# Graph message passing with typed edges, GRU update, residual add, normalisation

A Trainium2 kernel in raw Bass, and a series of changes to it. Each change is traced through the code, then its result is given.

The edges are split at rank `T0 * P`. For the first `T0` tiles, TensorE builds counts of source by destination in `psb` from one-hot matrices, multiplies them with `x` held as three bf16 terms in `xs`, and VectorE adds the result into `den`. For the other tiles, GpSimd gathers rows of `x` into the `RING` slots of `xg`, TensorE sums each group of four tiles with one-hot matmuls into `psg`, and VectorE adds that window into the circular buffer `ring` at a base taken from `gbI`. As destinations are completed, blocks of 256 nodes pass through the message product, the GRU gates, the residual add and the row normalisation. VectorE, TensorE and ScalarE follow the list `ITEMS`, and all engines are ordered by counted semaphores; `flag`, a count of violated bounds, selects between this path and a slow edge-by-edge path.

## The inputs

The reference program's inputs, by name, type and shape:

~~~text
x: float32 [12500, 128]
src: int32 [200000]
dst: int32 [200000]
edge_type_9: int32 [200000]
L0_gnn_W_msg: float32 [128, 128]
L0_gnn_b_msg: float32 [128]
L0_gnn_edge_embed: float32 [9, 128]
L0_gnn_W_ih: float32 [384, 128]
L0_gnn_W_hh: float32 [384, 128]
L0_gnn_b_ih: float32 [384]
L0_gnn_b_hh: float32 [384]
~~~

## The kernel

This version passes the check below.

~~~python
import math
import concourse.bass as bass
from concourse import mybir
from contextlib import ExitStack
N, H, E, NT = 12500, 128, 200000, 9
P = 128
G = 4
TILES = 1564
T0 = 492
NG = TILES - T0
GROUPS = NG // G
EP = TILES * P
W = 96
D = 15
NB = 3
DB = D // NB
HI = 98
TAIL = N - (HI - 1) * P
BC = DB * HI
RING = 34
KB = 3
ROUNDS = TILES // RING
GP = 384
DP = 512
BN = 256
LOW0 = 4 * BN
CB0 = 6
DCAP = BN * CB0
R = 15 * BN
NBLK = (N + BN - 1) // BN
ACC = N + 100
DUMP = N
EPS = 1e-5
MARGIN = 130.0
PARTS = 4
XC = 14
XH = HI // XC
LEAD = 5
REST = 14
AHEAD = 3
STEPS = (2, 3)
SHIFT = 3
DW = DCAP + D + 1
XS = 3 * HI * H // 2
F32 = mybir.dt.float32
BF16 = mybir.dt.bfloat16
F16 = mybir.dt.float16
I32 = mybir.dt.int32
U16 = mybir.dt.uint16
ALU = mybir.AluOpType
ACT = mybir.ActivationFunctionType
AX = mybir.AxisListType.X
ET = mybir.EngineType
def place(rank):
    return N * (rank / E) ** 2
def width(g):
    r = min(E, T0 * P + 512 * (g + 1))
    nodes = 512 * 2.0 * N * r / (E * E)
    return min(W, 4 * math.ceil((nodes + 7.0 * math.sqrt(512.0) * nodes / 512 + 4) / 4))
def dense_groups():
    out, t = [], 0
    while t < T0:
        best = 1
        for k in (2, 3, 4, 5, 6, 8, 12, 16):
            r = (t + k) * P
            per_node = E * E / (2.0 * N * r)
            if place(r) - place(t * P) + 5.5 * math.sqrt(P * k) / per_node + 1 <= D - 1:
                best = k
        best = min(best, T0 - t)
        out.append((t, best))
        t += best
    while len(out) % 4:
        i = max(range(len(out)), key=lambda j: out[j][1])
        t, k = out[i]
        out[i:i + 1] = [(t, k - k // 2), (t + k - k // 2, k // 2)]
    return out
DG = dense_groups()
QUADS = len(DG) // 4
def runs():
    out = []
    for j, (t, k) in enumerate(DG):
        if out and out[-1][2] == k:
            out[-1][3] += 1
        else:
            out.append([j, t, k, 1])
    return out
STAGES = ("hh", "ms", "ih", "rz", "t2", "th", "yt", "turn", "bn", "sd", "ln")
SLOTS = (("hh", "ms"), ("ih", "rz"), ("t2", "th", "zero"), ("yt",), ("turn",), ("bn", "sd"), ("ln",))
def dense_units():
    units = []
    for q in range(QUADS + 1):
        for s in range(4):
            if q < QUADS:
                t, k = DG[4 * q + s]
                units += [(0.75, ("B", 4 * q + s, e)) for e in range(t, t + k)]
            if q:
                units.append((2.2, ("F", q - 1, s)))
        if q:
            units.append((0.0, ("A", q - 1)))
    return units
def schedule():
    units = dense_units()
    total = sum(w for w, _ in units)
    items, lb, ub, low, clear = [], [], [], LOW0, LOW0 + 4 * BN
    blocks = list(range(CB0, NBLK))
    done, spent, active, late = 0, 0.0, [], None
    def step(more):
        nonlocal done, low, clear
        out = []
        for a in list(active):
            slot = a.pop(0)
            for it in slot:
                if it[0] == "zero":
                    clear = max(clear, BN * (it[2] + 1) + R)
            out += slot
            if not a:
                active.remove(a)
        if late is None:
            free = not active
        else:
            free = len(active) < 2 and (not active or len(SLOTS) - len(active[-1]) >= SHIFT - 1)
        if free and blocks:
            b = blocks[0]
            if b < CB0 or more:
                blocks.pop(0)
                slots = [[(s, done, b) for s in slot if s != "zero" or b >= CB0] for slot in SLOTS]
                if b >= CB0:
                    low = BN * (b + 1)
                    if b == CB0:
                        slots[0].insert(0, ("merge",))
                    elif (BN * b - LOW0) % R == 0:
                        slots[0].insert(0, ("wrap", b))
                done += 1
                active.append(slots)
        return out
    for g in range(GROUPS):
        lb.append(float(low))
        ub.append(float(clear - W))
        top = place(min(E, T0 * P + 512 * (g + 1)))
        assert top + MARGIN < clear - W
        chunks = [[("G", g)]]
        if g == 0:
            chunks.append([("dzero",)])
        if 2 * g <= XC:
            xi = [("X", c, k) for c, k in ((2 * g - 2, 1), (2 * g, 0), (2 * g - 1, 1), (2 * g + 1, 0))
                  if 0 <= c < XC]
            chunks += [[it] for it in xi]
        if 4 <= 4 + g < R // BN:
            chunks.append([("clear", 4 + g)])
            clear = LOW0 + BN * (5 + g)
        while units and g >= LEAD and spent <= total * (g - LEAD) / (GROUPS - REST - LEAD):
            w, u = units.pop(0)
            spent += w
            chunks.append([u])
        if not units and late is None and low > DCAP:
            late = done
            blocks = list(range(CB0)) + blocks
        n = STEPS[late is not None]
        for c in range(n):
            ready = blocks and (top - MARGIN >= BN * (blocks[0] + 1) or g == GROUPS - 1)
            chunks[(len(chunks) * c) // n].extend(step(ready))
        for c in chunks:
            items += c
    assert not units and late is not None
    while active or blocks:
        items += step(True)
    return items, lb, ub, late
ITEMS, LB, UB, LATE = schedule()
WG = [width(g) for g in range(GROUPS)]
ORDER = [it[2] for it in ITEMS if it[0] == "hh"]
def updates_before():
    n, out = 0, {}
    for it in ITEMS:
        out[it] = n
        n += {"G": 1, "A": 8, "zero": 1, "clear": 1, "dzero": 1, "merge": 2, "wrap": 2}.get(it[0], 0)
    return out
BEFORE = updates_before()
def wing(i, slow):
    return 0 if slow or i < LATE else (i - LATE + 1) % 2
def before(i, slow):
    j = i - 1
    while j >= 0 and wing(j, slow) != wing(i, slow):
        j -= 1
    return j + 1
def gnn_kernel(nc, x, xT, srcT, dstT, dstG, dstD, dstE, typT, low, wmT, bmsg, emb, wihT, whhT, bih, bhh, out):
    ctx = ExitStack()
    with ctx:
        def sb(name, shape, dt=F32):
            return ctx.enter_context(nc.sbuf_tensor(name, shape, dt))
        def pb(name, shape):
            return ctx.enter_context(nc.psum_tensor(name, shape, F32))
        def sem(name):
            return ctx.enter_context(nc.semaphore(name))
        mem = sb("mem", [P, XS + 2 * (R + W) + 2 * DW])
        xs = mem[:, 0:XS].bitcast(BF16).rearrange("p (c h f) -> p c h f", c=3, h=HI)
        ring = mem[:, XS:XS + 2 * (R + W)].rearrange("p (a n) -> p a n", a=2)
        den = mem[:, XS + 2 * (R + W):XS + 2 * (R + W) + 2 * DW].rearrange("p (a n) -> p a n", a=2)
        whole = mem[:, 0:2 * ACC].rearrange("p (a n) -> p a n", a=2)
        bbufs = sb("bbufs", [P, 2, HI * 4 * D], F16)
        Bb = [bbufs[:, k, :].rearrange("p (h d) -> p h d", h=HI) for k in range(2)]
        bbuf = bbufs[:, :, :].rearrange("p a n -> p (a n)").bitcast(F32)
        x1 = bbuf[:, HI * 2 * D:HI * 2 * D + 2 * XH * H].rearrange("p (c h f) -> p c h f", c=2, h=XH)
        gI = bbuf[:, 0:1536].bitcast(I32).rearrange("p (j e) -> p j e", j=3)
        dstI = bbuf[:, 1536:1536 + TILES].bitcast(I32)
        typI = bbuf[:, 3100:3100 + TILES].bitcast(I32)
        hiI = bbuf[:, 4664:4664 + T0].bitcast(I32)
        loI = bbuf[:, 4664 + T0:4664 + 2 * T0].bitcast(I32)
        idx = sb("idx", [P, TILES], I32)
        rel = sb("rel", [P, GROUPS, G], F16)
        key = sb("key", [P, T0], F16)
        lo = sb("lo", [P, T0], F16)
        dre = sb("dre", [P, T0], F16)
        typ = sb("typ", [P, TILES], F16)
        gbI = sb("gbI", [1, GROUPS], I32)
        dbI = sb("dbI", [1, len(DG)], I32)
        chk = bbuf[0:1, 0:GROUPS]
        vi = sb("vi", [1, 8])
        flag = sb("flag", [1, 1], I32)
        dbase = sb("dbase", [P, len(DG)])
        dmax = sb("dmax", [1, len(DG)])
        iota = sb("iota", [P, D * HI], F16)
        iotaF = sb("iotaF", [P, W])
        ident = sb("ident", [P, P])
        xg = sb("xg", [P, RING, H])
        ohs = sb("ohs", [P, AHEAD, G * W])
        lbF = ohs[0:1, :, :].rearrange("p a w -> p (a w)")[:, 0:3 * GROUPS].rearrange("p (a g) -> p a g", a=3)
        tohb = sb("tohb", [P, AHEAD, G, NT], BF16)
        ohk = sb("ohk", [P, KB, D * HI], BF16)
        ohl = sb("ohl", [P, KB, P], BF16)
        ohd = sb("ohd", [P, 2, 4, D], BF16)
        tohd = sb("tohd", [P, 2, 4, NT], BF16)
        tohs = sb("tohs", [P, NT])
        spare = sb("spare", [P, 1])
        mm = sb("mm", [P, 2, 3])
        md = sb("md", [P, 2, 4])
        cb = sb("cb", [NT, 2, 4 * D])
        wm = sb("wm", [P, H])
        em = sb("em", [NT, H])
        bmb = sb("bmb", [NT, H])
        wih = sb("wih", [P, 3 * H])
        whh = sb("whh", [P, 3 * H])
        bi = sb("bi", [P, 3])
        bh = sb("bh", [P, 3])
        bs = sb("bs", [P, 2])
        eps = sb("eps", [P, 1])
        xb = sb("xb", [P, 2, BN])
        arena = sb("arena", [P, 8 * BN])
        x2 = arena[:, 0:2 * XH * H].rearrange("p (c h f) -> p c h f", c=2, h=XH)
        temps = [arena[:, 0:6 * BN], mem[:, 0:6 * BN]]
        rzs = [a[:, 0:2 * BN].rearrange("p (a n) -> p a n", a=2) for a in temps]
        tns = [a[:, 2 * BN:5 * BN].rearrange("p (a n) -> p a n", a=3) for a in temps]
        yTs = [a[:, 5 * BN:6 * BN] for a in temps]
        yo = arena[:, 6 * BN:8 * BN].rearrange("p (a s h) -> p a s h", a=2, s=2)
        gm = arena[:, 0:2 * GP].rearrange("p (a g) -> p a g", a=2)
        dm = arena[:, 768:768 + 2 * DP].rearrange("p (a g) -> p a g", a=2)
        dI = mem[:, 0:512].bitcast(I32).rearrange("p (j e) -> p j e", j=4)
        st = sb("st", [P, 2, 6])
        mv = sb("mv", [P, 2, 2])
        rs = sb("rs", [P, 2])
        sd = sb("sd", [P, 2])
        g_d = nc.dram_tensor("g_scratch", (2 * GP,), F32, kind="Internal").ap()
        d_d = nc.dram_tensor("d_scratch", (2 * DP,), F32, kind="Internal").ap()
        psb = pb("psb", [P, NB, 512])
        psf = pb("psf", [P, 512])
        psg = pb("psg", [P, 512])
        pA = pb("pA", [P, 512])
        pB = pb("pB", [P, 512])
        pC = pb("pC", [P, 512])
        banks = [(pA[:, :], pB[:, :], pC[:, :]), (psb[:, 0, :], psb[:, 1, :], psb[:, 2, :])]
        g2 = psg[:, 0:2 * W].rearrange("p (a w) -> p a w", a=2)
        g2s = psg[:, 0:2 * P].rearrange("p (a w) -> p a w", a=2)
        names = ("s_idx s_gl s_dl s_dt s_tl s_lb s_w s_io s_id s_d s_mg s_md s_sg s_sd2 s_bg s_bd2 s_fl "
                 "s_used s_oh s_grp s_acc s_ok  s_kd s_bd s_eb s_fd s_toh s_tr s_sl s_main "
                 "s_pm s_ms s_hh s_pg s_rz s_t2 s_n s_y s_pt s_mv s_sd s_ln s_xb s_xc s_xe s_xl").split()
        S = {n: sem(n) for n in names}
        s_g = [sem(f"s_g{i}") for i in range(RING)]
        s_xd = [sem(f"s_xd{i}") for i in range(2)]
        s_x = [sem(f"s_x{i}") for i in range(2)]
        s_o = [sem(f"s_o{i}") for i in range(2)]
        def onehots(g):
            w = WG[g]
            f = ohs[:, g % AHEAD, 0:G * w]
            halves = f.bitcast(BF16).rearrange("p (g w k) -> p g w k", g=G, k=2)
            return f.rearrange("p (g w) -> p g w", g=G), halves[:, :, :, 1]
        def size(b):
            n = min(BN, N - b * BN)
            return b * BN, n, n // 2
        def read_flag(engine):
            return nc.values_load(flag[0:1, 0:1], engines=[engine], min_val=0, max_val=4 * GP,
                                  skip_runtime_bounds_check_because="a count of violated conditions")
        def store(sp, i):
            n0, n, q = size(ORDER[i])
            sp.wait_ge(S["s_ln"], i + 1)
            sp.dma_start(out[n0:n0 + n, :].rearrange("(p s) h -> p (s h)", s=2),
                         yo[0:q, i % 2, :, :].rearrange("p s h -> p (s h)")).then_inc(s_o[i % 2], 16)
        block = ctx.enter_context(nc.Block())
        @block.sync
        def _(sp):
            sp.dma_start(gI[:, :, :], dstG).then_inc(S["s_gl"], 16)
            sp.dma_start(dstI, dstT).then_inc(S["s_dt"], 16)
            sp.dma_start(typI, typT).then_inc(S["s_tl"], 16)
            sp.dma_start(lbF, low.rearrange("o (a g) -> o a g", a=3)).then_inc(S["s_lb"], 16)
            sp.wait_ge(S["s_mg"], 1)
            sp.dma_start(g_d.rearrange("(a p j) -> p a j", a=2, j=3), mm[:, :, :]).then_inc(S["s_sg"], 16)
            sp.wait_ge(S["s_sg"], 16)
            sp.dma_start(gm.rearrange("p a g -> p (a g)"), g_d.partition_broadcast(P)).then_inc(S["s_bg"], 16)
            sp.wait_ge(S["s_md"], 1)
            sp.dma_start(d_d.rearrange("(a p j) -> p a j", a=2, j=4), md[:, :, :]).then_inc(S["s_sd2"], 16)
            sp.wait_ge(S["s_sd2"], 16)
            sp.dma_start(dm.rearrange("p a g -> p (a g)"), d_d.partition_broadcast(P)).then_inc(S["s_bd2"], 16)
            sp.wait_ge(S["s_fl"], 1)
            bad = read_flag(ET.SP)
            with sp.If(bad == 0):
                for c in range(XC):
                    if c >= 2:
                        sp.wait_ge(S["s_xb"], c - 1)
                    h0 = c * XH
                    h1 = min(h0 + XH, HI - 1)
                    sp.dma_start(x1[:, c % 2, 0:h1 - h0, :],
                                 x[h0 * P:h1 * P, :].rearrange("(h p) f -> p h f", p=P)).then_inc(s_xd[c % 2], 16)
                sp.dma_start(x1[0:TAIL, (XC - 1) % 2, XH - 1, :], x[(HI - 1) * P:N, :]).then_inc(s_xd[(XC - 1) % 2], 16)
            for i, b in enumerate(ORDER):
                n0, n, q = size(b)
                if i >= 2:
                    sp.wait_ge(S["s_y"], i - 1)
                sp.dma_start(xb[:, i % 2, 0:n], xT[:, n0:n0 + n]).then_inc(s_x[i % 2], 16)
                if i >= 2:
                    store(sp, i - 2)
            for i in range(NBLK - 2, NBLK):
                store(sp, i)
            for j in range(2):
                sp.wait_ge(s_o[j], 16 * len(ORDER[j::2]))
        @block.gpsimd
        def _(pool):
            pool.iota(iota[:, :], [[1, D * HI]], base=0, channel_multiplier=0,
                      allow_small_or_imprecise_dtypes=True).then_inc(S["s_io"], 1)
            pool.iota(iotaF[:, :], [[1, W]], base=0, channel_multiplier=0,
                      allow_small_or_imprecise_dtypes=True).then_inc(S["s_io"], 1)
            pool.memset(ident[:, :], 0.0).then_inc(S["s_id"], 1)
            pool.wait_ge(S["s_id"], 1)
            pool.affine_select(out=ident[:, :], in_=ident[:, :], compare_op=ALU.not_equal, fill=1.0,
                               base=0, pattern=[[-1, P]], channel_multiplier=1).then_inc(S["s_id"], 1)
            pool.wait_ge(S["s_idx"], 16)
            def gather(p):
                if p >= RING:
                    pool.wait_ge(S["s_used"], p - RING + 1)
                pool.indirect_dma_start(
                    out=xg[:, p % RING, :], out_offset=None, in_=x,
                    in_offset=bass.IndirectOffsetOnAxis(ap=idx[:, p:p + 1], axis=0),
                ).then_inc(s_g[p % RING], 16)
            for p in range(NG):
                gather(p)
            pool.wait_ge(S["s_fl"], 1)
            bad = read_flag(ET.Pool)
            with pool.If(bad > 0):
                for p in range(NG, TILES):
                    gather(p)
        @block.vector
        def _(v):
            cnt = [0]
            def link(ins):
                cnt[0] += 1
                ins.then_inc(S["s_d"], 1)
                v.wait_ge(S["s_d"], cnt[0])
            def more(ins):
                cnt[0] += 1
                ins.then_inc(S["s_d"], 1)
            def settle():
                v.wait_ge(S["s_d"], cnt[0])
            v.wait_ge(S["s_gl"], 16)
            v.tensor_reduce(mm[:, 0, :], gI, AX, ALU.min)
            v.tensor_reduce(mm[:, 1, :], gI, AX, ALU.max).then_inc(S["s_mg"], 1)
            v.wait_ge(S["s_dl"], 16)
            v.tensor_reduce(md[:, 0, :], dI, AX, ALU.min)
            v.tensor_reduce(md[:, 1, :], dI, AX, ALU.max).then_inc(S["s_md"], 1)
            more(v.memset(vi[:, :], 0.0))
            v.wait_ge(S["s_tl"], 16)
            more(v.tensor_copy(typ[:, :], typI))
            v.wait_ge(S["s_dt"], 16)
            v.wait_ge(S["s_bg"], 16)
            more(v.tensor_tensor(rel[:, :, :], dstI[:, 0:NG].rearrange("p (g t) -> p g t", t=G),
                                 gm[:, 0, 0:GROUPS].unsqueeze(2).to_broadcast([P, GROUPS, G]), ALU.subtract))
            more(v.memset(ring[:, :, 0:4 * BN], 0.0))
            more(v.memset(ring[:, :, R:R + W], 0.0))
            more(v.memset(psg[:, 0:2 * W], 0.0))
            more(v.memset(eps[:, :], EPS))
            settle()
            v.wait_ge(S["s_lb"], 16)
            g0 = gm[0:1, 0, 0:GROUPS]
            link(v.tensor_tensor(chk, gm[0:1, 1, 0:GROUPS], g0, ALU.subtract))
            link(v.tensor_tensor(chk, chk, lbF[:, 2, :], ALU.is_ge))
            link(v.tensor_reduce(vi[:, 0:1], chk, AX, ALU.add))
            link(v.tensor_tensor(chk, lbF[:, 0, :], g0, ALU.is_gt))
            link(v.tensor_reduce(vi[:, 1:2], chk, AX, ALU.add))
            link(v.tensor_tensor(chk, lbF[:, 1, :], g0, ALU.is_lt))
            link(v.tensor_reduce(vi[:, 2:3], chk, AX, ALU.add))
            for _ in range(2):
                link(v.tensor_scalar(chk, g0, float(LOW0 + R), float(R), ALU.is_ge, ALU.mult))
                link(v.tensor_tensor(g0, g0, chk, ALU.subtract))
            more(v.tensor_scalar(gbI[:, :], g0, float(LOW0), None, ALU.subtract))
            v.wait_ge(S["s_bd2"], 16)
            v.wait_ge(S["s_idx"], 16)
            for j, t, k, n in runs():
                more(v.tensor_reduce(dbase[:, j:j + n],
                                     dm[:, 0, t:t + n * k].rearrange("p (n k) -> p n k", k=k), AX, ALU.min))
                more(v.tensor_reduce(dmax[:, j:j + n],
                                     dm[0:1, 1, t:t + n * k].rearrange("p (n k) -> p n k", k=k), AX, ALU.max))
            more(v.tensor_scalar(hiI, idx[:, NG:TILES], 7, None, ALU.arith_shift_right))
            more(v.tensor_scalar(loI, idx[:, NG:TILES], P - 1, None, ALU.bitwise_and))
            settle()
            more(v.tensor_copy(lo[:, :], loI))
            more(v.tensor_copy(dbI[:, :], dbase[0:1, :]))
            for j, t, k, n in runs():
                more(v.tensor_tensor(dre[:, t:t + n * k].rearrange("p (n k) -> p n k", k=k),
                                     dstI[:, NG + t:NG + t + n * k].rearrange("p (n k) -> p n k", k=k),
                                     dbase[:, j:j + n].unsqueeze(2).to_broadcast([P, n, k]), ALU.subtract))
            settle()
            more(v.scalar_tensor_tensor(out=key[:, :], in0=dre[:, :], scalar=float(HI), in1=hiI,
                                        op0=ALU.mult, op1=ALU.add))
            nd = len(DG)
            link(v.tensor_scalar(chk[:, 0:nd], dmax[:, :], float(DCAP), None, ALU.is_ge))
            link(v.tensor_reduce(vi[:, 3:4], chk[:, 0:nd], AX, ALU.add))
            link(v.tensor_tensor(chk[:, 0:nd], dmax[:, :], dbase[0:1, :], ALU.subtract))
            link(v.tensor_scalar(chk[:, 0:nd], chk[:, 0:nd], float(D), None, ALU.is_ge))
            link(v.tensor_reduce(vi[:, 4:5], chk[:, 0:nd], AX, ALU.add))
            link(v.tensor_reduce(chk[:, 0:1], vi[:, :], AX, ALU.add))
            v.tensor_copy(flag[:, :], chk[:, 0:1]).then_inc(S["s_fl"], 1)
            v.wait_ge(S["s_w"], 16 * 7)
            more(v.tensor_tensor(em[:, :], em[:, :], bmb[:, :], ALU.add))
            link(v.tensor_tensor(bs[:, :], bi[:, 0:2], bh[:, 0:2], ALU.add))
            v.wait_ge(S["s_io"], 2)
            v.wait_ge(S["s_fl"], 1)
            bad = read_flag(ET.DVE)
            def final(kind, i, b, slow, seen):
                n0, n, q = size(b)
                k = wing(i, slow)
                _, pB, pC = banks[k]
                r = rzs[k][:, :, 0:n]
                yT = yTs[k]
                o = (n0 - LOW0) % R
                t = tns[k][:, :, 0:n]
                xx = xb[:, i % 2, 0:n]
                if kind == "t2":
                    v.wait_ge(S["s_rz"], 2 * i + 2)
                    v.wait_ge(S["s_pg"], i + 1)
                    link(v.scalar_tensor_tensor(out=t[:, 0, :], in0=pB[:, 0:n], scalar=bh[:, 2:3],
                                                in1=r[:, 0, :], op0=ALU.add, op1=ALU.mult))
                    v.tensor_tensor(t[:, 1, :], t[:, 0, :], pB[:, BN:BN + n], ALU.add).then_inc(S["s_t2"], 1)
                elif kind == "yt":
                    v.wait_ge(S["s_n"], i + 1)
                    more(v.tensor_tensor(t[:, 0, :], xx, t[:, 2, :], ALU.subtract))
                    more(v.tensor_tensor(t[:, 1, :], xx, t[:, 2, :], ALU.add))
                    v.wait_ge(S["s_d"], cnt[0] - 1)
                    link(v.tensor_tensor(t[:, 0, :], t[:, 0, :], r[:, 1, :], ALU.mult))
                    v.wait_ge(S["s_pg"], i + 1)
                    v.tensor_tensor(yT[:, 0:n], t[:, 0, :], t[:, 1, :], ALU.add).then_inc(S["s_y"], 1)
                elif kind == "bn":
                    v.wait_ge(S["s_pt"], i + 1)
                    for s in range(2):
                        more(v.bn_stats(st[0:q, s, :], pC[0:q, BN + s * H:BN + (s + 1) * H]))
                    for s in range(2):
                        v.wait_ge(S["s_d"], cnt[0] - 1 + s)
                        ins = v.bn_aggr(mv[0:q, s, :], st[0:q, s, :])
                    ins.then_inc(S["s_mv"], 1)
                elif kind == "ln":
                    v.wait_ge(S["s_sd"], i + 1)
                    if i >= 2:
                        v.wait_ge(s_o[i % 2], 16 * (i // 2))
                    link(v.reciprocal(rs[0:q, :], sd[0:q, :]))
                    for s in range(2):
                        ins = v.tensor_scalar(yo[0:q, i % 2, s, :], pC[0:q, BN + s * H:BN + (s + 1) * H],
                                              mv[0:q, s, 0:1], rs[0:q, s:s + 1], ALU.subtract, ALU.mult)
                    ins.then_inc(S["s_ln"], 1)
                    v.wait_ge(S["s_ln"], i + 1)
                elif kind == "zero":
                    v.wait_ge(S["s_pm"], i + 1)
                    v.wait_ge(S["s_acc"], seen)
                    v.memset(ring[:, :, o:o + n], 0.0).then_inc(S["s_acc"], 1)
            linked = cnt[0]
            with v.If(bad == 0):
                settle()
                regs = {}
                def prepare(it):
                    if it[0] == "G":
                        g = it[1]
                        b, w = g % AHEAD, WG[g]
                        if g >= AHEAD:
                            v.wait_ge(S["s_grp"], g - AHEAD + 1)
                        v.tensor_tensor(onehots(g)[0], rel[:, g, :].unsqueeze(2).to_broadcast([P, G, w]),
                                        iotaF[:, 0:w].unsqueeze(1).to_broadcast([P, G, w]), ALU.is_equal)
                        v.tensor_tensor(tohb[:, b, :, :],
                                        typ[:, g * G:g * G + G].unsqueeze(2).to_broadcast([P, G, NT]),
                                        iotaF[:, 0:NT].unsqueeze(1).to_broadcast([P, G, NT]),
                                        ALU.is_equal).then_inc(S["s_oh"], 1)
                    elif it[0] == "B":
                        _, j, e = it
                        b = e % KB
                        if e >= KB:
                            v.wait_ge(S["s_kd"], e - KB + 1)
                        if e % 4 == 0:
                            m = e // 4 % 2
                            v.tensor_tensor(ohd[:, m, :, :], dre[:, e:e + 4].unsqueeze(2).to_broadcast([P, 4, D]),
                                            iota[:, 0:D].unsqueeze(1).to_broadcast([P, 4, D]), ALU.is_equal)
                            v.tensor_tensor(tohd[:, m, :, :],
                                            typ[:, NG + e:NG + e + 4].unsqueeze(2).to_broadcast([P, 4, NT]),
                                            iota[:, 0:NT].unsqueeze(1).to_broadcast([P, 4, NT]), ALU.is_equal)
                        v.tensor_scalar(ohl[:, b, :], iota[:, 0:P], lo[:, e:e + 1], None, ALU.is_equal)
                        v.tensor_scalar(ohk[:, b, :], iota[:, :], key[:, e:e + 1], None,
                                        ALU.is_equal).then_inc(S["s_ok"], 1)
                def load_bases(table, at, k, hi):
                    _, vals = nc.values_load_multi_w_load_instructions(
                        table[0:1, at:at + k], engines=[ET.DVE], min_val=0, max_val=hi,
                        skip_runtime_bounds_check_because="the least destination of a group is a node")
                    return vals
                def consume(it):
                    seen = BEFORE[it]
                    if it[0] == "G":
                        g = it[1]
                        if g % 4 == 0:
                            for j, q in enumerate(load_bases(gbI, g, min(4, GROUPS - g), R - 1)):
                                regs[g + j] = q
                        v.wait_ge(S["s_grp"], g + 1)
                        if seen:
                            v.wait_ge(S["s_acc"], seen)
                        d = ring[:, :, bass.ds(regs[g], WG[g])]
                        v.tensor_tensor(d, d, g2[:, :, 0:WG[g]], ALU.add).then_inc(S["s_acc"], 1)
                    elif it[0] == "X":
                        _, c, k = it
                        hs = slice(c * XH, (c + 1) * XH)
                        if k == 0:
                            v.wait_ge(S["s_xc"], c + 1)
                            v.tensor_tensor(x2[:, c % 2, :, :], x1[:, c % 2, :, :], xs[:, 0, hs, :],
                                            ALU.subtract).then_inc(S["s_xb"], 1)
                        else:
                            v.wait_ge(S["s_xe"], c + 1)
                            v.tensor_tensor(xs[:, 2, hs, :], x2[:, c % 2, :, :], xs[:, 1, hs, :],
                                            ALU.subtract).then_inc(S["s_xl"], 1)
                            v.wait_ge(S["s_xl"], c + 1)
                    elif it[0] == "dzero":
                        v.memset(den[:, :, :], 0.0).then_inc(S["s_acc"], 1)
                    elif it[0] == "clear":
                        o = it[1] * BN
                        v.memset(ring[:, :, o:o + BN], 0.0).then_inc(S["s_acc"], 1)
                    elif it[0] == "merge":
                        v.wait_ge(S["s_acc"], seen)
                        m = den[:, :, LOW0:DCAP]
                        v.tensor_tensor(m, m, ring[:, :, 0:DCAP - LOW0], ALU.add).then_inc(S["s_acc"], 1)
                        v.wait_ge(S["s_acc"], seen + 1)
                        v.memset(ring[:, :, 0:DCAP - LOW0], 0.0).then_inc(S["s_acc"], 1)
                    elif it[0] == "wrap":
                        v.wait_ge(S["s_acc"], seen)
                        m = ring[:, :, 0:W]
                        v.tensor_tensor(m, m, ring[:, :, R:R + W], ALU.add).then_inc(S["s_acc"], 1)
                        v.wait_ge(S["s_acc"], seen + 1)
                        v.memset(ring[:, :, R:R + W], 0.0).then_inc(S["s_acc"], 1)
                    elif it[0] == "A":
                        q = it[1]
                        bases = load_bases(dbI, 4 * q, 4, DCAP - 1)
                        v.wait_ge(S["s_fd"], q + 1)
                        for s in range(4):
                            v.wait_ge(S["s_acc"], seen + max(0, 2 * s - 1))
                            d = den[:, 0, bass.ds(bases[s], D)]
                            v.tensor_tensor(d, d, psf[:, s * D:(s + 1) * D], ALU.add).then_inc(S["s_acc"], 1)
                            if s:
                                v.wait_ge(S["s_acc"], seen + 2 * s)
                            c = den[0:NT, 1, bass.ds(bases[s], D)]
                            v.tensor_tensor(c, c, cb[:, q % 2, s * D:(s + 1) * D], ALU.add).then_inc(S["s_acc"], 1)
                    elif it[0] in STAGES or it[0] == "zero":
                        final(*it, False, seen)
                ahead = {None: [("G", 0)]}
                for kind, back in (("G", AHEAD - 1), ("B", KB - 1)):
                    own = [it for it in ITEMS if it[0] == kind]
                    for a, it in enumerate(own):
                        if it != ("G", 0):
                            ahead.setdefault(own[a - back] if a >= back else ("G", 0), []).append(it)
                for it in ahead[None]:
                    prepare(it)
                for it in ITEMS:
                    consume(it)
                    for nxt in ahead.get(it, []):
                        prepare(nxt)
            with v.Else():
                cnt[0] = linked
                settle()
                link(v.memset(mem[:, 0:2 * ACC], 0.0))
                v.drain().then_inc(S["s_sl"], 1)
                with v.Fori(0, ROUNDS) as i:
                    for s in range(RING):
                        t = i * RING + s
                        v.wait_ge(S["s_tr"], t + 1)
                        v.tensor_tensor(tohs[:, :], typ[:, bass.ds(t, 1)].to_broadcast([P, NT]),
                                        iotaF[:, 0:NT], ALU.is_equal).then_inc(S["s_toh"], 1)
                        v.wait_ge(S["s_tr"], t + 2)
                        v.memset(spare[:, :], 0.0)
                        with v.Fori(0, P) as e:
                            d = nc.values_load(dstE[0:1, bass.ds(t * P + e, 1)], engines=[ET.DVE],
                                               min_val=0, max_val=DUMP,
                                               skip_runtime_bounds_check_because="a destination is a node")
                            q = whole[:, :, bass.ds(d, 1)]
                            v.tensor_tensor(q, q, g2s[:, :, bass.ds(e, 1)], ALU.add)
                            v.drain()
                        v.drain().then_inc(S["s_sl"], 1)
                v.drain().then_inc(S["s_main"], 1)
                for i, b in enumerate(ORDER):
                    for s in STAGES:
                        final(s, i, b, True, 0)
        @block.tensor
        def _(pe):
            pe.wait_ge(S["s_fl"], 1)
            bad = read_flag(ET.PE)
            def final(kind, i, b, slow, seen):
                n0, n, q = size(b)
                xx = xb[:, i % 2, 0:n]
                w = wing(i, slow)
                p = before(i, slow)
                pA, pB, pC = banks[w]
                yT = yTs[w]
                if kind == "hh":
                    if slow:
                        pe.wait_ge(S["s_main"], 1)
                    else:
                        pe.wait_ge(S["s_acc"], seen)
                    o = (n0 - LOW0) % R
                    sums = whole[:, :, n0:n0 + n] if slow else \
                        den[:, :, n0:n0 + n] if b < CB0 else ring[:, :, o:o + n]
                    if p:
                        pe.wait_ge(S["s_ln"], p)
                    if w and p == 0:
                        pe.wait_ge(S["s_eb"], 3 * len(DG))
                    pe.matmul(pC[:, 0:n], wm[:, :], sums[:, 0, :], start=True, stop=False,
                              skip_group_check=True)
                    pe.matmul(pC[:, 0:n], em[:, :], sums[0:NT, 1, :], start=False, stop=True,
                              skip_group_check=True).then_inc(S["s_pm"], 1)
                    pe.wait_ge(s_x[i % 2], 16 * (i // 2 + 1))
                    if p:
                        pe.wait_ge(S["s_rz"], 2 * p)
                        pe.wait_ge(S["s_t2"], p)
                    for k, (bank, o) in enumerate(((pA, 0), (pA, BN), (pB, 0))):
                        pe.matmul(bank[:, o:o + n], whh[:, k * H:(k + 1) * H], xx, start=(o == 0),
                                  stop=(k == 2), skip_group_check=True)
                elif kind == "ih":
                    pe.wait_ge(S["s_ms"], i + 1)
                    for k, (bank, o) in enumerate(((pA, 0), (pA, BN), (pB, BN))):
                        ins = pe.matmul(bank[:, o:o + n], wih[:, k * H:(k + 1) * H], yT[:, 0:n], start=False,
                                        stop=True, skip_group_check=True)
                    ins.then_inc(S["s_pg"], 1)
                elif kind == "turn":
                    pe.wait_ge(S["s_y"], i + 1)
                    yv = yT[:, 0:n].rearrange("f (p s) -> f s p", s=2)
                    for s in range(2):
                        ins = pe.transpose(pC[0:q, BN + s * H:BN + (s + 1) * H], yv[:, s, :], ident[:, :])
                    ins.then_inc(S["s_pt"], 1)
            with pe.If(bad == 0):
                pe.wait_ge(S["s_id"], 2)
                for it in ITEMS:
                    if it[0] == "G":
                        g = it[1]
                        w = WG[g]
                        oh, oh16 = onehots(g)
                        pe.wait_ge(S["s_oh"], g + 1)
                        if g:
                            pe.wait_ge(S["s_acc"], BEFORE[("G", g - 1)] + 1)
                        for j in range(G):
                            p = g * G + j
                            pe.wait_ge(s_g[p % RING], 16 * (p // RING + 1))
                            pe.matmul(g2[:, 0, 0:w], xg[:, p % RING, :], oh[:, j, :], start=(j == 0),
                                      stop=(j == G - 1), skip_group_check=True).then_inc(S["s_used"], 1)
                        for j in range(G):
                            ins = pe.matmul(g2[0:NT, 1, 0:w], tohb[:, g % AHEAD, j, :], oh16[:, j, :], start=False,
                                            stop=(j == G - 1), skip_group_check=True)
                        ins.then_inc(S["s_grp"], 1)
                    elif it[0] == "B":
                        _, j, e = it
                        t_j, k_j = DG[j]
                        first, last = e == t_j, e == t_j + k_j - 1
                        pe.wait_ge(S["s_ok"], e + 1)
                        b = e % KB
                        for i in range(NB):
                            if j and first:
                                pe.wait_ge(S["s_eb"], 3 * (j - 1) + i + 1)
                            pe.matmul(psb[:, i, 0:BC], ohl[:, b, :], ohk[:, b, i * BC:(i + 1) * BC],
                                      start=first, stop=last, skip_group_check=True)
                        pe.matmul(psb[0:NT, 0, BC:BC + D], tohd[:, e // 4 % 2, e % 4, :], ohd[:, e // 4 % 2, e % 4, :],
                                  start=False,
                                  stop=last, skip_group_check=True).then_inc(S["s_kd"], 1)
                    elif it[0] == "F":
                        _, q, f = it
                        if f == 0:
                            pe.wait_ge(S["s_eb"], 3 * (4 * q + 4))
                            if q == 0:
                                pe.wait_ge(S["s_xl"], XC)
                            else:
                                pe.wait_ge(S["s_acc"], BEFORE[("A", q - 1)] + 8)
                        for h in range(HI * f // PARTS, HI * (f + 1) // PARTS):
                            kk = P if h < HI - 1 else TAIL
                            for c in range(3):
                                ins = pe.matmul(psf[:, 0:4 * D], xs[0:kk, c, h, :], Bb[q % 2][0:kk, h, :],
                                                start=(h == 0 and c == 0), stop=(h == HI - 1 and c == 2),
                                                skip_group_check=True)
                        if f == PARTS - 1:
                            ins.then_inc(S["s_fd"], 1)
                    elif it[0] in STAGES:
                        final(*it, False, BEFORE[it])
            with pe.Else():
                pe.wait_ge(S["s_id"], 2)
                pe.drain().then_inc(S["s_tr"], 1)
                with pe.Fori(0, ROUNDS) as i:
                    for s in range(RING):
                        t = i * RING + s
                        pe.wait_ge(s_g[s], (i + 1) * 16)
                        pe.wait_ge(S["s_toh"], t + 1)
                        pe.wait_ge(S["s_sl"], t + 1)
                        pe.transpose(g2s[:, 0, :], xg[:, s, :], ident[:, :]).then_inc(S["s_used"], 1)
                        pe.transpose(g2s[0:NT, 1, :], tohs[:, :], ident[:, :]).then_inc(S["s_tr"], 1)
                for i, b in enumerate(ORDER):
                    for s in STAGES:
                        final(s, i, b, True, 0)
        @block.scalar
        def _(act):
            act.dma_start(idx[:, :], srcT).then_inc(S["s_idx"], 16)
            act.dma_start(dI, dstD).then_inc(S["s_dl"], 16)
            act.dma_start(wm[:, :], wmT).then_inc(S["s_w"], 16)
            act.dma_start(em[:, :], emb).then_inc(S["s_w"], 16)
            act.dma_start(bmb[:, :], bmsg.partition_broadcast(NT)).then_inc(S["s_w"], 16)
            act.dma_start(wih[:, :], wihT).then_inc(S["s_w"], 16)
            act.dma_start(whh[:, :], whhT).then_inc(S["s_w"], 16)
            act.dma_start(bi[:, :], bih).then_inc(S["s_w"], 16)
            act.dma_start(bh[:, :], bhh).then_inc(S["s_w"], 16)
            act.wait_ge(S["s_fl"], 1)
            bad = read_flag(ET.Activation)
            def final(kind, i, b, slow):
                n0, n, q = size(b)
                w = wing(i, slow)
                p = before(i, slow)
                pA, _, pC = banks[w]
                rz, tn, msg = rzs[w], tns[w], yTs[w]
                if kind == "ms":
                    act.wait_ge(S["s_pm"], i + 1)
                    if p:
                        act.wait_ge(S["s_pt"], p)
                    if w and p == 0:
                        act.wait_ge(S["s_fd"], QUADS)
                    act.copy(msg[:, 0:n], pC[:, 0:n]).then_inc(S["s_ms"], 1)
                elif kind == "rz":
                    act.wait_ge(S["s_pg"], i + 1)
                    if p:
                        act.wait_ge(S["s_y"], p)
                    for k in range(2):
                        act.activation(rz[:, k, 0:n], pA[:, k * BN:k * BN + n], ACT.Sigmoid,
                                       bias=bs[:, k:k + 1]).then_inc(S["s_rz"], 1)
                elif kind == "th":
                    act.wait_ge(S["s_t2"], i + 1)
                    act.activation(tn[:, 2, 0:n], tn[:, 1, 0:n], ACT.Tanh, bias=bi[:, 2:3]).then_inc(S["s_n"], 1)
                elif kind == "sd":
                    act.wait_ge(S["s_mv"], i + 1)
                    if i:
                        act.wait_ge(S["s_ln"], i)
                    act.activation(sd[0:q, :], mv[0:q, :, 1], ACT.Sqrt, bias=eps[0:q, 0:1]).then_inc(S["s_sd"], 1)
            with act.If(bad == 0):
                for it in ITEMS:
                    if it[0] == "X":
                        _, c, k = it
                        hs = slice(c * XH, (c + 1) * XH)
                        if k == 0:
                            act.wait_ge(s_xd[c % 2], 16 * (c // 2 + 1) + (16 if c == XC - 1 else 0))
                            act.copy(xs[:, 0, hs, :], x1[:, c % 2, :, :]).then_inc(S["s_xc"], 1)
                        else:
                            act.wait_ge(S["s_xb"], c + 1)
                            act.copy(xs[:, 1, hs, :], x2[:, c % 2, :, :]).then_inc(S["s_xe"], 1)
                    elif it[0] == "B":
                        _, j, e = it
                        if e == sum(DG[j]) - 1:
                            q, s = j // 4, j % 4
                            act.wait_ge(S["s_kd"], e + 1)
                            if s == 0 and q >= 2:
                                act.wait_ge(S["s_fd"], q - 1)
                                act.wait_ge(S["s_acc"], BEFORE[("A", q - 2)] + 8)
                            if j == 4:
                                act.wait_ge(S["s_xb"], XC)
                            for i in range(NB):
                                o = s * D + i * DB
                                ins = act.copy(Bb[q % 2][:, :, o:o + DB].rearrange("p h d -> p d h"),
                                               psb[:, i, 0:BC].rearrange("p (d h) -> p d h", d=DB))
                                if i == 0:
                                    ins = act.copy(cb[:, q % 2, s * D:(s + 1) * D], psb[0:NT, 0, BC:BC + D])
                                ins.then_inc(S["s_eb"], 1)
                    elif it[0] in STAGES:
                        final(*it, False)
            with act.Else():
                for i, b in enumerate(ORDER):
                    for s in STAGES:
                        final(s, i, b, True)
def kernel(x, src, dst, edge_type_9, L0_gnn_W_msg, L0_gnn_b_msg, L0_gnn_edge_embed, L0_gnn_W_ih,
           L0_gnn_W_hh, L0_gnn_b_ih, L0_gnn_b_hh):
    import numpy as np
    import concourse.bacc as bacc
    from concourse.bass_utils import run_bass_kernel_spmd
    cut = T0 * P
    def lay(a):
        return np.ascontiguousarray(a)
    def turned(a, fill):
        a = np.asarray(a)
        return np.concatenate([a[cut:], np.full(EP - E, fill, a.dtype), a[:cut]])
    def by_tile(a, fill):
        return lay(turned(a, fill).reshape(TILES, P).T)
    def repeated(a, n):
        return np.concatenate([a, np.repeat(a[-1:], n - a.shape[0])])
    x, dst = np.asarray(x), np.asarray(dst)
    arrays = {
        "x": lay(x),
        "xT": lay(x.T),
        "srcT": by_tile(src, 0),
        "dstT": by_tile(dst, -1),
        "dstG": repeated(dst[cut:], GP * G * P).reshape(P, 3, G * P),
        "dstD": repeated(dst[:cut], DP * P).reshape(P, 4, P),
        "dstE": turned(dst, DUMP).reshape(1, EP),
        "typT": by_tile(edge_type_9, 0),
        "low": np.array([LB + UB + [float(w) for w in WG]], np.float32),
        "wmT": lay(np.asarray(L0_gnn_W_msg).T),
        "bmsg": lay(np.asarray(L0_gnn_b_msg)),
        "emb": lay(np.asarray(L0_gnn_edge_embed)),
        "wihT": lay(np.asarray(L0_gnn_W_ih).T),
        "whhT": lay(np.asarray(L0_gnn_W_hh).T),
        "bih": lay(np.asarray(L0_gnn_b_ih).reshape(3, H).T),
        "bhh": lay(np.asarray(L0_gnn_b_hh).reshape(3, H).T),
    }
    nc = bacc.Bacc("TRN2", target_bir_lowering=False, num_devices=1)
    args = [nc.dram_tensor(f"in_{k}", a.shape, mybir.dt.from_np(a.dtype), kind="ExternalInput").ap()
            for k, a in arrays.items()]
    out = nc.dram_tensor("out_0", (N, H), F32, kind="ExternalOutput").ap()
    gnn_kernel(nc, *args, out)
    r = run_bass_kernel_spmd(nc, [{f"in_{k}": a for k, a in arrays.items()}], core_ids=[0])
    return r.results[0]["out_0"]
~~~

## The check

Each version is built for the chip and then run in the instruction-level simulator with its race detector on. The run must end, and the outputs must be finite and agree with the reference within bounds. A version can fail by a data race (a PSUM bank conflict among them), a semaphore race, a deadlock, NaN or inf, wrong values, a read of memory that it has not written, or a refusal by the build. The simulator fills memory that was never written with NaN and refuses most reads of bytes that still belong to an earlier tile.

## Change 1, to the kernel above

~~~diff
--- before.py
+++ after.py
@@ -6,7 +6,7 @@
 P = 128
 G = 4
 TILES = 1564
-T0 = 492
+T0 = 428
 NG = TILES - T0
 GROUPS = NG // G
 EP = TILES * P
@@ -23,10 +23,10 @@
 GP = 384
 DP = 512
 BN = 256
-LOW0 = 4 * BN
-CB0 = 6
+LOW0 = 3 * BN
+CB0 = 5
 DCAP = BN * CB0
-R = 15 * BN
+R = 16 * BN
 NBLK = (N + BN - 1) // BN
 ACC = N + 100
 DUMP = N
@@ -213,7 +213,7 @@
         typ = sb("typ", [P, TILES], F16)
         gbI = sb("gbI", [1, GROUPS], I32)
         dbI = sb("dbI", [1, len(DG)], I32)
-        chk = bbuf[0:1, 0:GROUPS]
+        chk = bbuf[0:1, 5520:5520 + GROUPS]
         vi = sb("vi", [1, 8])
         flag = sb("flag", [1, 1], I32)
         dbase = sb("dbase", [P, len(DG)])
~~~

The change lowers `T0` to 428, moves `LOW0`, `CB0` and `R` to 3, 5 and 16 blocks, and places `chk` at offset 5520 of `bbuf`. Two things are to be checked: whether `chk` lies inside `bbuf` and clear of every view still live while it is written, and whether the destinations on either side of the new cut respect `LB` from `LOW0` and `DCAP`.

`bbufs` holds 2 × 98 × 60 fp16 values, so `bbuf` is 5880 fp32 words wide. At `T0 = 428` there are (1564 − 428) / 4 = 284 groups, and `chk` covers words 5520 to 5803. `dstI` ends at 3100, `typI` at 4664, `hiI` at 5092, and `loI` at 4664 + 856 = 5520. The second half of `Bb` does cover `chk`, but ScalarE fills it behind `act.wait_ge(S["s_fl"], 1)`, which the last read of `chk`, the copy into `flag`, raises. `chk` is inside and clear.

The cut is rank 428 × 128 = 54784, which `place` puts at node 12500 × 0.27392² ≈ 938. `LB` starts at `LOW0` = 768 and `DCAP` is 1280, so the groups begin above the one and the dense destinations end below the other.

The rest fits the new constants: node 12499 gets base 12499 − 768 − 2 × 4096 = 3539, below `R`, and `mem` needs 18816 + 8384 + 2592 = 29792 words, the same total as with the old constants. `flag` is 0 and the bases are right.

Verdict: it passes the check.

Result: the version passed the check.

## Change 2, to the kernel above

~~~diff
--- before.py
+++ after.py
@@ -6,7 +6,7 @@
 P = 128
 G = 4
 TILES = 1564
-T0 = 492
+T0 = 428
 NG = TILES - T0
 GROUPS = NG // G
 EP = TILES * P
~~~

The change lowers `T0` from 492 to 428, moving 64 tiles from the dense part to the grouped part, and leaves `LOW0`, `CB0` and `R` unchanged. Two things are to be checked: whether the kernel's output is right on the branch that `flag` selects when a group's least destination is compared with `LB`, and whether `schedule()` meets its asserts with the larger `GROUPS`.

The cut is now rank 428 × 128 = 54784, and `place` gives 12500 × 0.27392² ≈ 938 there. `LB` begins at `LOW0` = 1024. Groups 0 to 4 start near nodes 938, 956, 973, 991 and 1009, so `ALU.is_gt` against `lbF[:, 0, :]` counts them into `vi[:, 1:2]`. `flag` is positive and every engine takes the slow branch.

There VectorE reads `g2s[:, :, bass.ds(e, 1)]` on all 128 partitions, for `e` from 0 to 127. `g2s` spans 256 columns of `psg`, but `v.memset(psg[:, 0:2 * W], 0.0)` covers 192. The transpose into `g2s[0:NT, 1, :]` writes columns 128 to 255 on partitions 0 to 8 only. At `e` = 64 of the first tile, column 192 is read on partitions 9 to 127, where nothing was written. The matmul with `em` takes `sums[0:NT, 1, :]`, so a chip's output would not be harmed.

`schedule()` itself holds: at group 0, 956 + 130 is below 2048 − 96, and each zeroed block lifts `clear` 3840 nodes past its end. The read of unwritten `psg` decides.

Verdict: it reads memory that it has not written, or goes out of bounds.

Result: the version read memory that it had not written, or went out of bounds.

~~~text
RuntimeError: Attempt to read data for psum tensor psg (id: 3) accessed memory that's partially uninitialized
~~~

## Change 3, to the kernel above

~~~diff
--- before.py
+++ after.py
@@ -6,7 +6,7 @@
 P = 128
 G = 4
 TILES = 1564
-T0 = 492
+T0 = 476
 NG = TILES - T0
 GROUPS = NG // G
 EP = TILES * P
@@ -17,7 +17,7 @@
 HI = 98
 TAIL = N - (HI - 1) * P
 BC = DB * HI
-RING = 34
+RING = 23
 KB = 3
 ROUNDS = TILES // RING
 GP = 384
~~~

The change lowers `T0` from 492 to 476 and shrinks the gather ring `RING` from 34 slots to 23. Two things are to be checked: whether `ROUNDS` times `RING` covers exactly `TILES`, with the waits on `s_used` and `s_g` protecting each reused slot of `xg`, and whether the destinations at the new cut lie within the bounds set by `LOW0` and `DCAP`.

1564 = 23 × 68, so `ROUNDS` is 68 and no tile is left over. `gather(p)` waits for `s_used` at `p - RING + 1`, that is p − 22. Each matmul on `xg` adds one, and the Trainium skill's page "TensorE: Matmul & The Clock Gate" states that matmuls complete in program order, so the wait means matmul p − 23, the last reader of slot `p % RING`, has finished. TensorE waits for `s_g[p % RING]` at 16 × (p // 23 + 1). Each slot has its own semaphore with one gather in flight, so this is a full landing. A group takes four slots of 23, so the two waits cannot block each other.

The new cut is rank 476 × 128 = 60928, and `place` gives 12500 × 0.30464² ≈ 1160. That is 136 above `LOW0` = 1024 and 376 below `DCAP` = 1536, so neither count in `vi` rises and the fast branch runs.

The views fit as well: there are 1088 / 4 = 272 groups, `lbF` uses 816 of 1152 words, and `loI` ends at 4664 + 952 = 5616 of 5880.

Verdict: it passes the check.

Result: the version passed the check.

## Change 4, to the kernel above

~~~diff
--- before.py
+++ after.py
@@ -26,7 +26,7 @@
 LOW0 = 4 * BN
 CB0 = 6
 DCAP = BN * CB0
-R = 15 * BN
+R = 13 * BN
 NBLK = (N + BN - 1) // BN
 ACC = N + 100
 DUMP = N
@@ -38,6 +38,7 @@
 LEAD = 5
 REST = 14
 AHEAD = 3
+SWITCH = 25
 STEPS = (2, 3)
 SHIFT = 3
 DW = DCAP + D + 1
~~~

The change shortens the accumulation ring `R` from 15 blocks to 13 and adds a constant `SWITCH` that nothing reads. Two things are to be checked: whether the two subtraction passes on `g0` bring every base in `gbI` below `R`, and whether `schedule()` clears ring blocks early enough that `top + MARGIN` stays below `clear - W` for every group.

`R` is now 13 × 256 = 3328. The loop `for _ in range(2):` subtracts `R` from `g0` wherever it is at least `LOW0 + R`, and `gbI` then takes off 1024. Two passes reach only nodes below 1024 + 3 × 3328 = 11008, while nodes run to 12499. A group whose least destination is 12000 gets base 12000 − 6656 − 1024 = 4320, beyond `R`.

A row of `ring` is `R + W` = 3424 words, so that group's sums are added at word 896 of the next row, the one with the type counts, and its counts go on into `den`. The block stage reads node 12000 at (12000 − 1024) % 3328 = 992, where these messages are missing. The bounds in `vi` were counted on `g0` before the subtraction, and `load_bases` skips its runtime check, so `flag` stays 0.

`schedule()` does hold. A block starts once `top` passes its end by 130, its zero is in the third of seven slots, and each zero sets `clear` 3328 nodes past the block, while a group advances at most 64 nodes. `SWITCH` is unread. Outputs of the last nodes are therefore wrong.

Verdict: it gives wrong values.

Result: the version gave wrong values.

~~~text
output 0 (12500, 128): relative error 1.875e-01 (under 2e-2 is asked for); farthest at (12238, 35): -1.7108826637268066 for -4.747524261474609
~~~

## Change 5, on top of change 1

~~~diff
--- before.py
+++ after.py
@@ -6,7 +6,7 @@
 P = 128
 G = 4
 TILES = 1564
-T0 = 428
+T0 = 492
 NG = TILES - T0
 GROUPS = NG // G
 EP = TILES * P
@@ -213,7 +213,7 @@
         typ = sb("typ", [P, TILES], F16)
         gbI = sb("gbI", [1, GROUPS], I32)
         dbI = sb("dbI", [1, len(DG)], I32)
-        chk = bbuf[0:1, 5520:5520 + GROUPS]
+        chk = bbuf[0:1, 0:GROUPS]
         vi = sb("vi", [1, 8])
         flag = sb("flag", [1, 1], I32)
         dbase = sb("dbase", [P, len(DG)])
~~~

The change raises `T0` from 428 to 492 and returns `chk` to the start of `bbuf`, keeping `LOW0`, `CB0` and `R` at 3, 5 and 16 blocks. Two things are to be checked: whether the destinations of the first `T0 * P` edges stay below `DCAP`, and whether every read of `gI` has finished before `chk` is first written over it.

The cut is rank 492 × 128 = 62976, and `place` gives 12500 × 0.31488² ≈ 1239. `DCAP` is 5 × 256 = 1280, so the largest dense destination is about 40 nodes below it, and `vi[:, 3:4]` counts nothing. The grouped edges also start near 1239, above `LB` at 768. Two passes on `g0` bring node 12499 to base 12499 − 768 − 8192 = 3539, below `R` = 4096.

`chk` now covers words 0 to 267 of `bbuf`, inside `gI` (0 to 1535) and short of `dstI` at 1536. `gI` is read by the two reduces into `mm`. The second raises `s_mg`, and the first stands ahead of it in a VectorE queue that the Trainium skill's page "PSUM — Partial Sum Buffer" gives as strict FIFO. SP waits for `s_mg`, stores `mm`, waits for `s_sg` at 16 and loads `gm`, which raises `s_bg`. VectorE passes `v.wait_ge(S["s_bg"], 16)` ahead of the first write to `chk`, so both reads are over.

`loI` ends at 4664 + 984 = 5648 of 5880 words. The fast path runs on correct bases.

Verdict: it passes the check.

Result: the version passed the check.
